# A change to a kernel

A Trainium2 kernel in raw Bass. Each change is traced through the code before it is run; then its result is given, and at the end why.

## The inputs

From the reference program:

~~~python
kernel_name = 'mk_adaln_d4_jaxref_r8_522ac5'
~~~

The reference program's inputs, by name, type and shape:

~~~text
L0_attn_x: float32 [16, 256, 128]
L0_attn_W_in: float32 [128, 512]
L0_attn_b_in: float32 [512]
L0_attn_conv_k: float32 [4, 1, 256]
L0_attn_conv_b: float32 [256]
L0_attn_A_log: float32 [256, 16]
L0_attn_W_xp: float32 [256, 48]
L0_attn_b_xp: float32 [48]
L0_attn_W_dt: float32 [16, 256]
L0_attn_b_dt: float32 [256]
L0_attn_D_ssm: float32 [256]
L0_attn_W_out: float32 [256, 128]
L0_attn_b_out: float32 [128]
L0_ffn_w_gate: float32 [352, 128]
L0_ffn_w_up: float32 [352, 128]
L0_ffn_w_down: float32 [128, 352]
L0_c: float32 [16, 128]
L0_wmod: float32 [128, 768]
L1_attn_Wq: float32 [128, 128]
L1_attn_bq: float32 [128]
L1_attn_Wk: float32 [128, 128]
L1_attn_bk: float32 [128]
L1_attn_Wv: float32 [128, 128]
L1_attn_bv: float32 [128]
L1_attn_Wo: float32 [128, 128]
L1_attn_bo: float32 [128]
L1_attn_lq1: float32 [16, 8]
L1_attn_lk1: float32 [16, 8]
L1_attn_lq2: float32 [16, 8]
L1_attn_lk2: float32 [16, 8]
L1_attn_gn_w: float32 [16, 8]
L1_attn_gn_b: float32 [16, 8]
L1_ffn_Wqkv: float32 [6, 128, 3072]
L1_ffn_q_scale: float32 [6, 64]
L1_ffn_k_scale: float32 [6, 64]
L1_ffn_Wo: float32 [6, 1024, 128]
L1_ffn_ln_g: float32 [6, 128]
L1_ffn_ln_b: float32 [6, 128]
L1_ffn_W1: float32 [6, 128, 682]
L1_ffn_b1: float32 [6, 682]
L1_ffn_W2: float32 [6, 341, 128]
L1_ffn_b2: float32 [6, 128]
L1_c: float32 [16, 128]
L1_wmod: float32 [128, 768]
L2_attn_Wq: float32 [128, 128]
L2_attn_bq: float32 [128]
L2_attn_Wk: float32 [128, 32]
L2_attn_bk: float32 [32]
L2_attn_Wv: float32 [128, 32]
L2_attn_bv: float32 [32]
L2_attn_Wo: float32 [128, 128]
L2_attn_bo: float32 [128]
L2_ffn_router_w: float32 [128, 8]
L2_ffn_router_b: float32 [8]
L2_ffn_routed_w1: float32 [8, 128, 64]
L2_ffn_routed_w3: float32 [8, 128, 64]
L2_ffn_routed_w2: float32 [8, 64, 128]
L2_ffn_shared_w1: float32 [2, 128, 64]
L2_ffn_shared_w3: float32 [2, 128, 64]
L2_ffn_shared_w2: float32 [2, 64, 128]
L2_c: float32 [16, 128]
L2_wmod: float32 [128, 768]
L3_attn_w_q: float32 [1024, 128]
L3_attn_w_k: float32 [1024, 128]
L3_attn_w_v: float32 [1024, 128]
L3_attn_w_o: float32 [128, 1024]
L3_ffn_w1: float32 [512, 128]
L3_ffn_b1: float32 [512]
L3_ffn_w2: float32 [128, 512]
L3_ffn_b2: float32 [128]
L3_c: float32 [16, 128]
L3_wmod: float32 [128, 768]
~~~

## The kernel

This version passes the check below. Parts that the changes do not touch are left out, as marked.

~~~python
from contextlib import ExitStack
import numpy as np
import concourse.bass as bass
from concourse import mybir
P = 128
ALU = mybir.AluOpType
ACT = mybir.ActivationFunctionType
AX = mybir.AxisListType
F32 = mybir.dt.float32
BF16 = mybir.dt.bfloat16
I32 = mybir.dt.int32
LAYERS = 4
# ... lines 13 to 34 left out
    core.B, core.S, core.D = x_in.shape
    def sb(name, shape, dt=F32):
        return ctx.enter_context(nc.sbuf_tensor(name, shape, dt))
# ... lines 38 to 44 left out
    nc, B, S = core.nc, core.B, core.S
    TT = B * S // P
    with ExitStack() as ctx:
        sg = Signals(nc, ctx, "ld")
        def sb(name, shape, dt=F32):
            return ctx.enter_context(nc.sbuf_tensor(name, shape, dt))
# ... lines 51 to 131 left out
    nc, B, S = core.nc, core.B, core.S
# ... lines 133 to 135 left out
        sg = Signals(nc, ctx, "st")
# ... lines 137 to 161 left out
def wait(eng, sem, value):
    if not isinstance(value, int) or value > 0:
        eng.wait_ge(sem, value)
def pairs(eng, count, body):
    body(0, 0)
    if count > 1:
        body(1, 1)
    if count > 2:
        with eng.Fori(1, count // 2) as i:
            body(2 * i, 0)
            body(2 * i + 1, 1)
class AdaNorm:
    def __init__(self, core, ctx, sg, layer, shift, scale, buffers=None):
        nc = core.nc
        self.core, self.sg, self.layer, self.shift, self.scale = core, sg, layer, shift, scale
        self.items = core.B // 2
        W = self.W = 2 * core.S
# ... lines 179 to 181 left out
        self.ps_mean, self.ps_var = None, None
# ... lines 183 to 185 left out
        sg, core = self.sg, self.core
# ... lines 187 to 198 left out
        nc, sg, core = self.core.nc, self.sg, self.core
# ... lines 200 to 215 left out
        nc, sg, core = self.core.nc, self.sg, self.core
# ... lines 217 to 242 left out
class SmallHeads:
    H, DH = 16, 8
    def __init__(self, core, ctx, sg, name, causal, v_cols):
        nc, S = core.nc, core.S
        self.core, self.sg, self.causal, self.v_cols = core, sg, causal, v_cols
        def sb(n, shape, dt=F32):
            return ctx.enter_context(nc.sbuf_tensor(f"{name}_{n}", shape, dt))
        def psum(n, shape, dt=F32):
            return ctx.enter_context(nc.psum_tensor(f"{name}_{n}", shape, dt))
# ... lines 252 to 272 left out
        sg, nc = self.sg, self.core.nc
# ... lines 274 to 281 left out
        sg, H = self.sg, self.H
# ... lines 283 to 317 left out
    def dve(self, dve, n, j):
        nc, sg, H = self.core.nc, self.sg, self.H
        def copy(h):
            dve.wait_ge(sg["turned"], H * n + h + 1)
            wait(dve, sg["values"], H * n + h - 1)
            if self.causal:
                nc.vector.tensor_copy(self.probT[:, h % 2, 0, :], self.ps_t[:, h % 2, 0, :])
                nc.vector.tensor_copy(self.probT[:, h % 2, 1, P:2 * P], self.ps_t[:, h % 2, 1, P:2 * P]).then_inc(sg["probT"], 1)
            else:
                nc.vector.tensor_copy(self.probT[:, h % 2, :, :], self.ps_t[:, h % 2, :, :]).then_inc(sg["probT"], 1)
# ... lines 328 to 341 left out
    def act(self, act, n, j):
        nc, sg, H = self.core.nc, self.sg, self.H
        for h in range(H):
# ... lines 345 to 348 left out
            for qt in range(2):
                ks = self.keys(qt)
                last = nc.scalar.activation(self.prob[:, h % 3, qt, 0:ks], self.ps_s[:, h % 3, qt, 0:ks], ACT.Exp,
                                            bias=self.nmax[:, j, h, qt:qt + 1], accum_out=self.total[:, j, h, qt:qt + 1])
            last.then_inc(sg["exp"], 1)
    def dve_out(self, dve, n, j, recip, out):
        nc, sg, H = self.core.nc, self.sg, self.H
# ... lines 356 to 364 left out
def shape_constants(T):
    f32 = np.float32
    out = {}
    S, DH, H = T["L0_attn_x"].shape[1], 8, 16
# ... lines 369 to 380 left out
    def spread(w, swap, group):
        to = np.zeros(w.shape[:-1] + (4, P), w.dtype)
        for h in range(H):
            src = (h // 4 if group else h) * DH
            for d in range(DH):
                to[..., h // 4, 32 * (h % 4) + d] = w[..., src + (d ^ 1 if swap else d)]
        return to
# ... lines 388 to 396 left out
    E = T["L2_ffn_router_w"].shape[1]
# ... lines 398 to 433 left out
    FT = (FF + P - 1) // P
# ... lines 435 to 456 left out
def stage_binary_ffn(core, T):
    nc, B, S = core.nc, core.B, core.S
    H = T["L3_ffn_w1"].shape[0]
    HT = H // P
    W = 2 * S
    with ExitStack() as ctx:
        sg = Signals(nc, ctx, "bf")
        def sb(name, shape, dt=F32):
            return ctx.enter_context(nc.sbuf_tensor("bf_" + name, shape, dt))
        def psum(name, shape, dt=F32):
            return ctx.enter_context(nc.psum_tensor("bf_" + name, shape, dt))
        ln = AdaNorm(core, ctx, sg, 3, SHIFT_B, SCALE_B)
# ... lines 469 to 475 left out
        tmp = sb("tmp", [P, 2, W])
# ... lines 477 to 479 left out
        ln.ps_mean, ln.ps_var = ps_w[:, :, :, :].rearrange("p a b c -> p a (b c)"), ps_o
# ... lines 481 to 490 left out
        def _(pe):
# ... lines 492 to 500 left out
            def item(n, j):
# ... lines 502 to 513 left out
        def _(act):
# ... lines 515 to 522 left out
            def item(n, j):
                wait(act, sg["out"], n - 1)
                for t in range(HT):
                    act.wait_ge(sg["hidden"], HT * n + t + 1)
                    nc.scalar.activation(hid[:, j, t, :], ps_h[:, t, :], ACT.Gelu, bias=b1[:, t:t + 1]).then_inc(sg["gelu"], 1)
                act.wait_ge(sg["out"], n + 1)
                wait(act, sg["added"], n - 1)
                nc.scalar.activation(tmp[:, j, :], ps_o[:, j, :], ACT.Identity, bias=b2[:, 0:1]).then_inc(sg["biased"], 1)
            pairs(act, items, item)
        @block.vector
        def _(dve):
# ... lines 534 to 552 left out
            def item(n, j):
                dve.wait_ge(sg["biased"], n + 1)
                for k in range(2):
                    last = add_residual(core, sg, dve, n, tmp[:, j, k * S:(k + 1) * S], 2 * n + k, 3, GATE_B)
                last.then_inc(sg["added"], 1)
# ... lines 558 to 561 left out
        self.nc, self.sg, self.name = core.nc, sg, name
# ... lines 563 to 570 left out
        nc, sg, name = self.nc, self.sg, self.name
# ... lines 572 to 576 left out
        sg, name = self.sg, self.name
# ... lines 578 to 581 left out
    def dve(self, dve, n, src, dst, read=0):
        nc, sg, name, shape = self.nc, self.sg, self.name, [P, self.blocks, 16]
# ... lines 584 to 618 left out
def stage_fp4_ffn(core, T):
    nc, B, S = core.nc, core.B, core.S
    I = T["L0_ffn_w_gate"].shape[0]
    IT = (I + P - 1) // P
    IB = I // 16
    DB = P // 16
    rows = [min(P, I - t * P) for t in range(IT)]
    with ExitStack() as ctx:
        sg = Signals(nc, ctx, "fp")
        def sb(name, shape, dt=F32):
            return ctx.enter_context(nc.sbuf_tensor("fp_" + name, shape, dt))
        def psum(name, shape, dt=F32):
            return ctx.enter_context(nc.psum_tensor("fp_" + name, shape, dt))
        ln = AdaNorm(core, ctx, sg, 0, SHIFT_B, SCALE_B)
# ... lines 633 to 647 left out
        ps_a = psum("ps_a", [P, 512])
        ps_b = psum("ps_b", [P, 512])
# ... lines 650 to 653 left out
        ln.ps_mean, ln.ps_var = ps_g, ps_u
# ... lines 655 to 666 left out
        def run(eng, first, item):
            first()
            pairs(eng, B - 2, item)
            item(B - 2, 0, nxt=1)
            item(B - 1, 1, nxt=0)
# ... lines 672 to 674 left out
        def _(pool):
# ... lines 676 to 681 left out
            def first():
# ... lines 683 to 687 left out
            def item(n, j, nxt=2):
                if nxt == 2:
                    fixed(n + 2, j)
                if nxt:
                    qx.pool(pool, n + 1)
                qh.pool(pool, n)
            run(pool, first, item)
        @block.tensor
        def _(pe):
# ... lines 697 to 741 left out
            def first():
# ... lines 743 to 748 left out
            def item(n, j, nxt=2):
                if not fresh(n):
                    back(n - 1)
                if nxt:
                    project(n + 1)
                if nxt == 2:
                    turn_h(n + 2, j)
# ... lines 756 to 758 left out
        def _(act):
# ... lines 760 to 787 left out
            def first():
# ... lines 789 to 795 left out
            def item(n, j, nxt=2):
                if not fresh(n):
                    hidden_turned(n - 1)
                qh.act(act, n, hid[:, :, :].rearrange(blocked, b=16), sg["hid"])
                if nxt:
                    gates(n + 1)
                if nxt == 2:
                    tokens(n + 2)
# ... lines 804 to 806 left out
        def _(dve):
# ... lines 808 to 822 left out
            def first():
# ... lines 824 to 833 left out
            def item(n, j, nxt=2):
                hidden(n)
                if nxt:
                    quantize_tokens(n + 1)
                if not fresh(n):
                    residual(n - 1)
                quantize_hidden(n)
# ... lines 841 to 845 left out
def stage_gqa_attention(core, T):
    nc, B, S = core.nc, core.B, core.S
    H, DH, R, K, TOP = 16, 8, 4, 32, 16
    PAIRS, GROUPS = H // 2 * B, H // R * B
    ITEM = H // 2
    SLOTS = ITEM * (B + 4)
    with ExitStack() as ctx:
        sg = Signals(nc, ctx, "gq")
        def sb(name, shape, dt=F32):
            return ctx.enter_context(nc.sbuf_tensor("gq_" + name, shape, dt))
        def psum(name, shape, dt=F32):
            return ctx.enter_context(nc.psum_tensor("gq_" + name, shape, dt))
        ln = AdaNorm(core, ctx, sg, 2, SHIFT_A, SCALE_A)
# ... lines 859 to 879 left out
        tmp = sb("tmp", [P, 2, S])
# ... lines 881 to 886 left out
        ln.ps_mean = ps_s[:, :, :, :].rearrange("p a b s -> p a (b s)")
        ln.ps_var = ps_st
        LOADS = 9
# ... lines 890 to 936 left out
        def _(pe):
# ... lines 938 to 1026 left out
            for slot in range(SLOTS):
# ... lines 1028 to 1045 left out
                first, second = due(slot, 3, 1, PAIRS), due(slot, 8, 1, PAIRS)
# ... lines 1047 to 1170 left out
def stage_diff_attention(core, T):
    nc, B, S = core.nc, core.B, core.S
    H, DH, R, K = 16, 8, 4, 32
    PAIRS, GROUPS = H // 2 * B, H // R * B
    ITEM = H // 2
    SLOTS = ITEM * (B + 4)
    with ExitStack() as ctx:
        sg = Signals(nc, ctx, "df")
        def sb(name, shape, dt=F32):
            return ctx.enter_context(nc.sbuf_tensor("df_" + name, shape, dt))
        def psum(name, shape, dt=F32):
            return ctx.enter_context(nc.psum_tensor("df_" + name, shape, dt))
        ln = AdaNorm(core, ctx, sg, 1, SHIFT_A, SCALE_A)
# ... lines 1184 to 1186 left out
        bias = sb("bias", [P, 2, 4])
# ... lines 1188 to 1206 left out
        tmp = sb("tmp", [P, 2, S])
# ... lines 1208 to 1213 left out
        ln.ps_mean = ps_s[:, :, :, :].rearrange("p a b s -> p a (b s)")
        ln.ps_var = ps_st[:, :, :, :].rearrange("p a b s -> p a (b s)")
        LOADS = 8
# ... lines 1217 to 1234 left out
        def _(pe):
# ... lines 1236 to 1323 left out
            for slot in range(SLOTS):
# ... lines 1325 to 1343 left out
                first, second = due(slot, 3, 1, PAIRS), due(slot, 8, 1, PAIRS)
# ... lines 1345 to 1352 left out
        def _(act):
# ... lines 1354 to 1358 left out
            def query(u):
# ... lines 1360 to 1363 left out
                for s in range(2):
                    last = nc.scalar.activation(q[:, n % 2, g + s, :], ps_p[:, s, :], ACT.Identity,
                                                bias=qbias[:, g + s:g + s + 1], scale=qscale[:, g + s:g + s + 1])
# ... lines 1367 to 1389 left out
            def spread(n):
                act.wait_ge(sg["g_var"], n + 1)
                nc.scalar.activation(stat[:, n % 2, 3:4], ps_i[:, 1, 1:2], ACT.Ln, bias=core.eps[:, 0:1]).then_inc(sg["g_log"], 1)
                act.wait_ge(sg["g_log"], n + 1)
                nc.scalar.activation(stat[:, n % 2, 4:5], stat[:, n % 2, 3:4], ACT.Exp, scale=-0.5).then_inc(sg["g_rstd"], 1)
# ... lines 1395 to 1507 left out
def stage_causal_attention(core, T):
    nc, B, S = core.nc, core.B, core.S
    OT = T["L3_attn_w_q"].shape[0] // P
    INV = float(OT * P) ** -0.5
    with ExitStack() as ctx:
        sg = Signals(nc, ctx, "ca")
        def sb(name, shape, dt=F32):
            return ctx.enter_context(nc.sbuf_tensor("ca_" + name, shape, dt))
        def psum(name, shape, dt=F32):
            return ctx.enter_context(nc.psum_tensor("ca_" + name, shape, dt))
        ln = AdaNorm(core, ctx, sg, 3, SHIFT_A, SCALE_A)
# ... lines 1519 to 1533 left out
        ps_c = psum("ps_c", [P, 2, 2, S])
        ln.ps_mean = ps_s[:, :, :, :].rearrange("p a b s -> p a (b s)")
        ln.ps_var = ps_t[:, :, :, :].rearrange("p a b s -> p a (b s)")
# ... lines 1537 to 1543 left out
        def _(pool):
# ... lines 1545 to 1549 left out
            def item(n, j):
                pool.wait_ge(sg["h"], B // 2)
                wait(pool, sg["scores"], n - 1)
                pool.tensor_copy(h_fixed[:, j, :], ln.h[:, bass.ds(n, 1), :].rearrange("p b s -> p (b s)")).then_inc(sg["h_fixed"], 1)
            pairs(pool, B, item)
        @block.tensor
        def _(pe):
# ... lines 1557 to 1591 left out
            def item(n, j):
                front(n, j)
                if not (isinstance(n, int) and n == 0):
                    back(n - 1, 1 - j)
# ... lines 1596 to 1598 left out
        def _(act):
# ... lines 1600 to 1611 left out
            def back(n, j):
                act.wait_ge(sg["turned"], n + 1)
                wait(act, sg["mixed"], n - 1)
                act.copy(probT[:, j, :, :], ps_t[:, j, 0:3, :]).then_inc(sg["probT"], 1)
                act.wait_ge(sg["mixed"], n + 1)
                wait(act, sg["out"], n - 1)
                act.copy(mix[:, j, :], ps_c[:, j, 0, :]).then_inc(sg["mix"], 1)
            def item(n, j):
                front(n, j)
                if not (isinstance(n, int) and n == 0):
                    back(n - 1, 1 - j)
# ... lines 1623 to 1625 left out
        def _(dve):
# ... lines 1627 to 1643 left out
            def back(n, j):
                dve.wait_ge(sg["exp"], n + 1)
                nc.vector.reciprocal(total[:, j, :], total[:, j, :]).then_inc(sg["recip"], 1)
                dve.wait_ge(sg["recip"], n + 1)
                nc.vector.tensor_scalar(prob[:, j, 0, :], prob[:, j, 0, :], total[:, j, 0:1], None, ALU.mult)
                nc.vector.tensor_scalar(prob[:, j, 1:3, :].rearrange("p a b -> p (a b)"),
                                        prob[:, j, 1:3, :].rearrange("p a b -> p (a b)"), total[:, j, 1:2], None,
                                        ALU.mult).then_inc(sg["normed"], 1)
                dve.wait_ge(sg["out"], n + 1)
                add_residual(core, sg, dve, n, ps_c[:, j, 1, :], n, 3, GATE_A).then_inc(sg["added"], 1)
            def item(n, j):
                front(n, j)
                if not (isinstance(n, int) and n == 0):
                    back(n - 1, 1 - j)
            pairs(dve, B, item)
            back(B - 1, 1)
def stage_local_transformer(core, T):
    nc, B, S = core.nc, core.B, core.S
    L = T["L1_ffn_Wqkv"].shape[0]
    INNER = T["L1_ffn_Wqkv"].shape[2] // 3
    DH, WIN = 64, 32
    H = INNER // DH
    FF = T["L1_ffn_W2"].shape[1]
    FT = (FF + P - 1) // P
    WINDOWS = S // WIN
    frows = [min(P, FF - t * P) for t in range(FT)]
    with ExitStack() as ctx:
        sg = Signals(nc, ctx, "lt")
        def sb(name, shape, dt=F32):
            return ctx.enter_context(nc.sbuf_tensor("lt_" + name, shape, dt))
        def psum(name, shape, dt=F32):
            return ctx.enter_context(nc.psum_tensor("lt_" + name, shape, dt))
        z = sb("z", [P, 2, WINDOWS, 8, WIN])
        parts = z[:, :, :, :, :].rearrange("p a w i q -> p (a w i q)").rearrange("p (k j w) -> p k j w", k=4, j=2)
        ln = AdaNorm(core, ctx, sg, 1, SHIFT_B, SCALE_B, [parts[:, k, :, :] for k in range(3)])
# ... lines 1679 to 1715 left out
        ln.ps_mean = ps[:, 0:2, 0:2 * S]
        ln.ps_var = ps[:, 2:4, 0:2 * S]
# ... lines 1718 to 1732 left out
        def run(eng, body, next_layer):
# ... lines 1734 to 1747 left out
        def _(sp):
# ... lines 1749 to 1754 left out
            def other_halves(m):
                sp.wait_ge(sg["xw"], m.n + 1)
                sp.sem_inc(sg["fetch_step"], 1)
# ... lines 1758 to 1760 left out
            def front_weights(l):
# ... lines 1762 to 1764 left out
                sp.dma_start(scales[:, :, :, :].rearrange("p a b d -> p (a b d)"),
                             T["L1_scales"][one, :].to_broadcast([P, 4 * DH])).then_inc(sg["front_in"], 16)
# ... lines 1767 to 1773 left out
            def body(back, front, layer_ends=False):
# ... lines 1775 to 1777 left out
                sp.sem_inc(sg["fetch_step"], 1)
                if layer_ends:
# ... lines 1780 to 1783 left out
                    sp.sem_inc(sg["fetch_step"], 1)
                    tokens(0, 0)
                    sp.wait_ge(sg["qk_proj"], 4 * (front.n + 1))
                    sp.sem_inc(sg["fetch_step"], 1)
                    sp.wait_ge(sg["table"], front.l + 1)
                    sp.sem_inc(sg["fetch_step"], 1)
                    sp.wait_ge(sg["folded"], 2 * (front.l + 1))
                    sp.sem_inc(sg["fetch_step"], 1)
                    front_weights(front.l + 1)
                else:
                    sp.wait_ge(sg["y_ffn"], front.n + 2)
                    sp.sem_inc(sg["fetch_step"], 1)
                    tokens(front.b + 1, 1 - front.j)
                other_halves(front)
            def next_layer(l, back, front):
                if back is None:
                    sp.sem_inc(sg["xs0"], 32)
                    sp.sem_inc(sg["xs1"], 32)
                    sp.sem_inc(sg["xw_moved"], 32 * AHEAD)
# ... lines 1803 to 1809 left out
                else:
                    sp.wait_ge(sg["x_turned"], front.n)
                    sp.sem_inc(sg["fetch_step"], 1)
                    sp.wait_ge(sg["y_ffn"], front.n + 2)
                    sp.sem_inc(sg["fetch_step"], 1)
# ... lines 1815 to 1817 left out
                    sp.sem_inc(sg["fetch_step"], 1)
# ... lines 1819 to 1821 left out
        def _(pool):
# ... lines 1823 to 1827 left out
            for t in range(2):
                pool.tensor_copy(mask[:, t, :, :], maskf[:, t, :, :].to_broadcast([P, H // 2, 2 * WIN])).then_inc(sg["zeros"], 1)
            for name, each in (("added", 4), ("qk", 4), ("prob", 2)):
                pool.sem_inc(sg[name], AHEAD * each)
# ... lines 1832 to 1858 left out
        def _(pe):
            for name, each in (("qk_proj", 4), ("z_made", 8), ("p_turned", 2), ("attn_out", 1), ("qk_turned", 4), ("f_mean", 1),
                               ("scores", 16), ("f_sumsq", 1), ("f_up", 2), ("x_turned", 1), ("f_down", 1)):
                pe.sem_inc(sg[name], AHEAD * each)
            ln.pe(pe)
            pe.wait_ge(sg["ln_log"], B // 2)
# ... lines 1865 to 1907 left out
            def weigh(m, i, to):
                t, pair = i // 2, i % 2
                for w in (2 * pair, 2 * pair + 1):
                    for k in range(2):
                        r, c = 64 * k, 512 * k + 256 * (w % 2)
                        copy, i_w = window(4 * t + w, k)
# ... lines 1914 to 2007 left out
            def next_layer(l, back, front):
# ... lines 2009 to 2013 left out
                for g in range(H // 2):
                    for k in range(2):
                        r = 64 * k
                        last = pe.matmul((C, Bb)[k][:, P * g:P * g + P], wvT[r:r + 64, g, :], wo[r:r + 64, g, :], start=True, stop=True,
                                         tile_position=(r, 0))
# ... lines 2019 to 2023 left out
        def _(act):
            for name, each in (("square", 4), ("rnorm", 4), ("ln_norm", 4), ("qkT", 4), ("exp", 2), ("pT", 2), ("xw", 1), ("z", 4), ("xs2", 1),
                               ("f_square", 1), ("f_log", 1), ("f_var", 1), ("gelu", 1)):
                act.sem_inc(sg[name], AHEAD * each)
# ... lines 2028 to 2039 left out
            def turned_qk(m, u, src):
# ... lines 2041 to 2044 left out
                act.copy(dst, src.rearrange("p (g s) -> p g s", s=P)).then_inc(sg["qkT"], 1)
# ... lines 2046 to 2048 left out
            def turned_p(m, t, src):
                act.wait_ge(sg["p_turned"], 2 * m.n + t + 1)
                act.wait_ge(sg["z_made"], 8 * m.n + 4 * t - 4)
                act.copy(probT[:, t, :, :].rearrange("p i q -> p (i q)"), src).then_inc(sg["pT"], 1)
            def turned_x(m):
# ... lines 2054 to 2056 left out
                act.copy(xw[:, 0, :, :].rearrange("p w d -> p (w d)"), C[:, 0:4 * P]).then_inc(sg["xw"], 1)
            def weighed(n, i, src):
# ... lines 2059 to 2061 left out
                act.copy(dst, src.rearrange("p (k c) -> p k c", k=2)).then_inc(sg["z"], 1)
            def ffn_tokens(n):
# ... lines 2064 to 2066 left out
                act.copy(xs2[64:P, 1:S], yb[64:P, 0:S - 1]).then_inc(sg["xs2"], 1)
# ... lines 2068 to 2071 left out
            def ffn_rstd(n):
                act.wait_ge(sg["f_sumsq"], n.n + 1)
                act.wait_ge(sg["xn"], n.n)
                nc.scalar.activation(rstd[:, :], D[:, 0:S], ACT.Ln, bias=core.eps[:, 0:1]).then_inc(sg["f_log"], 1)
                act.wait_ge(sg["f_log"], n.n + 1)
                nc.scalar.activation(rstd[:, :], rstd[:, :], ACT.Exp, scale=-0.5).then_inc(sg["f_var"], 1)
            def gelu(n):
                act.wait_ge(sg["f_up"], 2 * n.n + 1)
                act.wait_ge(sg["ffn_h"], n.n)
                for t in range(FT):
                    last = nc.scalar.activation(gel[0:frows[t], t, :], A[0:frows[t], S * t:S * t + S], ACT.Gelu,
                                                bias=vecs[0:frows[t], 3 + FT + t:4 + FT + t])
# ... lines 2084 to 2127 left out
            def next_layer(l, back, front):
                body(back, front)
                for k in range(2):
                    act.wait_ge(sg["fold_made"], 2 * (l + 1))
                    act.copy(fold[:, k, :, :].rearrange("p g n -> p (g n)"), (C, Bb)[k]).then_inc(sg["folded"], 1)
            run(act, body, next_layer)
        @block.vector
        def _(dve):
            for name, each in (("qk_read", 4), ("sumsq", 4), ("floor", 4), ("max", 2), ("s_read", 2), ("sum", 2), ("recip", 2), ("y_attn", 1),
                               ("f_centered", 1), ("xn0", 1), ("xn", 1), ("ffn_h", 1)):
                dve.sem_inc(sg[name], AHEAD * each)
            dve.sem_inc(sg["y_ffn"], AHEAD + B)
            ln.dve(dve)
            dve.wait_ge(sg["c_in"], 32)
            def rotate(m, u):
# ... lines 2143 to 2147 left out
                nc.vector.tensor_tensor(qk[:, u, :, :], src, table[:, t, a, 0, :, :].to_broadcast([P, H, DH]), ALU.mult)
                dve.wait_ge(sg["added"], 4 * m.n + u - 1)
                for k in range(2):
                    last = nc.vector.tensor_tensor(rot[:, u % 2, :, HD * k:HD * k + HD], src[:, :, HD * (1 - k):HD * (1 - k) + HD],
                                                   table[:, t, a, 1, :, HD * k:HD * k + HD].to_broadcast([P, H, HD]), ALU.mult)
# ... lines 2153 to 2160 left out
            def softmax(m, t, src):
# ... lines 2162 to 2166 left out
                nc.vector.tensor_tensor(prob[:, t, :, :], s, nmax[:, t, :, :].to_broadcast([P, H, 2 * WIN]), ALU.subtract).then_inc(sg["s_read"], 1)
# ... lines 2168 to 2240 left out
            run(dve, body, next_layer)
# ... lines 2242 to 2244 left out
def stage_mamba(core, T):
    nc, B, S = core.nc, core.B, core.S
    C2 = T["L0_attn_conv_b"].shape[0]
    CT = C2 // P
    R = T["L0_attn_W_dt"].shape[0]
# ... lines 2250 to 2257 stand in the diff
            return ctx.enter_context(nc.sbuf_tensor("mb_" + name, shape, dt))
        def psum(name, shape, dt=F32):
# ... lines 2260 to 2312 stand in the diff
                sp.dma_start(b_in[:, :], T["L0_attn_b_in"].rearrange("(t p) -> p t", p=P)).then_inc(sg["w_in"], 16)
# ... lines 2314 to 2354 stand in the diff
                    pool.tensor_tensor(taps[:, k, t, :], core.ident[:, :], kern[:, k, t:t + 1].to_broadcast([P, P]), ALU.mult)
# ... lines 2356 to 2365 stand in the diff
                    pool.wait_ge(sg["silu_x"], n + 1)
                    pool.tensor_tensor(u[:, j, :, 0, :], dt[:, j, :, :], cz[:, j, 0:CT, :], ALU.mult).then_inc(sg["u"], 1)
# ... lines 2368 to 2374 stand in the diff
            pe.wait_ge(sg["ln_log"], B // 2)
# ... lines 2376 to 2395 stand in the diff
                pe.wait_ge(sg["read"], G * n + g + 1)
                for k in range(2):
                    last = pe.matmul(ps_y[:, :], core.ident[:, :], read[:, g % 2, :, k, :], start=(g == 0 and k == 0),
                                     stop=(g == G - 1 and k == 1))
                    if g == 0 and k == 0:
                        for t in range(CT):
# ... lines 2402 to 2407 stand in the diff
                    summed(n - 1, 1 - j, G - 1)
            def phase(n, j, g):
                hb = ln.h[:, bass.ds(n, 1), :].rearrange("p b s -> p (b s)")
                if g == 0:
                    wait(pe, sg["relu"], n)
                    wait(pe, sg["soft_abs"], n)
# ... lines 2414 to 2440 stand in the diff
                    summed(n, j, G - 1)
                if g == 1:
# ... lines 2443 to 2462 stand in the diff
                wait(act, sg["scanned"], G * n + g - 1)
                for t in range(CT):
                    for k in range(2):
                        last = nc.scalar.activation(decay[:, g % 2, t, k, 1:], dt[:, j, t, 1:], ACT.Exp,
                                                    scale=A[:, t, 2 * g + k:2 * g + k + 1])
                last.then_inc(sg["decay"], 1)
            def phase(n, j, g):
                if g == 0:
                    act.wait_ge(sg["x_proj"], n + 1)
                    for t in range(CT):
                        last = nc.scalar.activation(xpad[:, t, TAPS - 1:], ps_a[:, t, :], ACT.Identity, bias=b_in[:, t:t + 1])
# ... lines 2474 to 2480 stand in the diff
                    last.then_inc(sg["silu_x"], 1)
                    act.wait_ge(sg["z_proj"], n + 1)
                    wait(act, sg["y_gated"], n - 1)
                    for t in range(CT):
                        last = nc.scalar.activation(cz[:, j, 2 + t, :], ps_z[:, t, :], ACT.Silu, bias=b_in[:, 2 + t:3 + t])
                    last.then_inc(sg["silu_z"], 1)
# ... lines 2487 to 2493 stand in the diff
                    for t in range(CT):
                        last = nc.scalar.activation(soft[:, t, :], ps_a[:, t, :], ACT.Abs, bias=cols[:, 1, t:t + 1])
                    last.then_inc(sg["soft_abs"], 1)
                    act.wait_ge(sg["soft_abs"], n + 1)
                    nc.scalar.activation(soft[:, :, :], soft[:, :, :], ACT.Exp, scale=-1.0).then_inc(sg["soft_exp"], 1)
# ... lines 2499 to 2514 stand in the diff
            def here(n, j, g):
                dve.wait_ge(sg["drive"], G * n + g + 1)
                dve.wait_ge(sg["decay"], G * n + g + 1)
                wait(dve, sg["read"], G * n + g - 1)
                nc.vector.tensor_tensor_scan(state[:, g % 2, :, :, :].rearrange("p a b s -> p (a b s)"),
                                             decay[:, g % 2, :, :, :].rearrange("p a b s -> p (a b s)"),
                                             drive[:, g % 2, :, :, :].rearrange("p a b s -> p (a b s)"), 0.0,
                                             ALU.mult, ALU.add).then_inc(sg["scanned"], 1)
                dve.wait_ge(sg["scanned"], G * n + g + 1)
# ... lines 2524 to 2530 stand in the diff
                    wait(dve, sg["decay"], G * (n - 1))
                    wait(dve, sg["u"], n - 1)
                    for t in range(CT):
                        last = nc.vector.tensor_scalar(dt[:, j, t, :], ps_a[:, t, :], cols[:, 1, t:t + 1], 0.0, ALU.add, ALU.max)
                    last.then_inc(sg["relu"], 1)
# ... lines 2536 to 2539 left out
            def back(n, j, g):
                if g == 0:
                    dve.wait_ge(sg["summed"], G * (n + 1))
                    dve.wait_ge(sg["silu_z"], n + 1)
                    wait(dve, sg["out"], n - 1)
                    nc.vector.tensor_tensor(y[:, j, :, :].rearrange(flat), ps_y[:, :], cz[:, j, 2:4, :].rearrange(flat),
                                            ALU.mult).then_inc(sg["y_gated"], 1)
                if g == 3:
                    dve.wait_ge(sg["biased"], n + 1)
# ... lines 2549 to 2555 stand in the diff
    PAIRS = E // 2 + 1
    W = 2 * S
    TT = W // P
    with ExitStack() as ctx:
        sg = Signals(nc, ctx, "mo")
        def sb(name, shape, dt=F32):
            return ctx.enter_context(nc.sbuf_tensor("mo_" + name, shape, dt))
        def psum(name, shape, dt=F32):
            return ctx.enter_context(nc.psum_tensor("mo_" + name, shape, dt))
        ln = AdaNorm(core, ctx, sg, 2, SHIFT_B, SCALE_B)
# ... lines 2566 to 2570 left out
        spread = sb("spread", [E, PAIRS - 1, P])
# ... lines 2572 to 2586 left out
        ln.ps_mean, ln.ps_var = ps_r, ps_g
# ... lines 2588 to 2590 left out
        def _(sp):
            sp.dma_start(wr[:, :], T["L2_ffn_router_w"]).then_inc(sg["w_in"], 16)
            sp.dma_start(br[:, 0, :], T["L2_ffn_router_b"].rearrange("(a n) -> a n", a=1).to_broadcast([P, E])).then_inc(sg["w_in"], 16)
# ... lines 2594 to 2596 left out
            sp.dma_start(spread[:, :, :], T["moe_spread"]).then_inc(sg["w_in"], 16)
        @block.gpsimd
        def _(pool):
            def item(n, j):
                pool.wait_ge(sg["h"], items)
                wait(pool, sg["logits"], n - 1)
                pool.tensor_copy(h_fixed[:, j, :], ln.h[:, bass.ds(2 * n, 2), :].rearrange("p b s -> p (b s)")).then_inc(sg["h_fixed"], 1)
            pairs(pool, items, item)
        @block.tensor
        def _(pe):
            ln.pe(pe)
            pe.wait_ge(sg["ln_log"], items)
# ... lines 2609 to 2620 left out
            pairs(pe, items, route)
            pe.wait_ge(sg["gateT"], items)
            def item(n, j):
                h2 = ln.h[:, bass.ds(2 * n, 2), :].rearrange("p b s -> p (b s)")
                def up(e):
# ... lines 2626 to 2630 left out
                    if e < PAIRS - 1:
                        last = pe.matmul(ps_g[:, 0, :], spread[:, e, :], gatesT[:, bass.ds(W * n, W)], start=True, stop=True)
# ... lines 2633 to 2644 left out
            items_loop(pe, items, item)
        @block.scalar
        def _(act):
            ln.act(act)
            def route(n, j):
# ... lines 2650 to 2652 left out
                act.copy(gatesT[:, bass.ds(W * n, W)], ps_r[0:E, 1, :]).then_inc(sg["gateT"], 1)
            pairs(act, items, route)
            def item(n, j):
                for e in range(PAIRS):
                    act.wait_ge(sg["up"], PAIRS * n + e + 1)
                    wait(act, sg["hid"], PAIRS * n + e - 1)
                    nc.scalar.activation(act1[:, e % 2, :], ps_h[:, e % 2, 0, :], ACT.Silu).then_inc(sg["silu"], 1)
            items_loop(act, items, item)
        @block.vector
        def _(dve):
            ln.dve(dve)
            dve.wait_ge(sg["w_in"], 16 * 6)
            def route(n, j):
# ... lines 2666 to 2671 left out
                nc.vector.tensor_tensor(logit[:, :, :], ps, br[:, :, :].to_broadcast([P, TT, E]), ALU.add).then_inc(sg["logit_read"], 1)
                dve.wait_ge(sg["logit_read"], n + 1)
                for k, src in enumerate((logit, rest)):
# ... lines 2675 to 2678 left out
                    if k == 0:
                        nc.vector.tensor_tensor(best[:, 0, :, :], cand[:, :, :], ctop[:, :, :].to_broadcast([P, TT, E]), ALU.is_equal).then_inc(sg["best"], 1)
# ... lines 2681 to 2689 left out
                nc.vector.tensor_tensor(gate[:, j, :, :], logit[:, :, :], top[:, 0, :, :].to_broadcast([P, TT, E]), ALU.subtract).then_inc(sg["shifted"], 1)
# ... lines 2691 to 2698 left out
                nc.vector.tensor_tensor(gate[:, j, :, :], gate[:, j, :, :], gsum[:, :, :].to_broadcast([P, TT, E]), ALU.mult).then_inc(sg["gate"], 1)
            pairs(dve, items, route)
            def item(n, j):
# ... lines 2702 to 2728 left out
    arrays, T = {}, {}
# ... lines 2730 to 2732 left out
        T[name] = nc.dram_tensor(f"in_{name}", a.shape, mybir.dt.from_np(a.dtype), kind="ExternalInput").ap()
# ... lines 2734 to 2738 left out
~~~

## The check

Each version is built for the chip and then run in the instruction-level simulator with its race detector on. The run must end, and the outputs must be finite and agree with the reference within bounds. A version can fail by a data race, a semaphore race, a deadlock, NaN or inf, wrong values, a read of memory that it has not written, or a refusal by the build. The simulator fills memory that was never written with NaN and refuses most reads of bytes that still belong to an earlier tile.

## Change 1, to the kernel above

~~~diff
--- before.py
+++ after.py
@@ -2250,8 +2250,8 @@
     N = T["L0_attn_A_log"].shape[1]
     TAPS = T["L0_attn_conv_k"].shape[0]
     G = N // 2
-    BC = 2 * N
-    assert CT == 2 and BC == 32
+    ROW_C, ROW_DT = 32, 64
+    assert CT == 2 and N <= ROW_C and R <= ROW_C
     with ExitStack() as ctx:
         sg = Signals(nc, ctx, "mb")
         def sb(name, shape, dt=F32):
@@ -2260,53 +2260,75 @@
             return ctx.enter_context(nc.psum_tensor("mb_" + name, shape, dt))
         ln = AdaNorm(core, ctx, sg, 0, SHIFT_A, SCALE_A)
         w_in = sb("w_in", [P, 4, P])
-        w_xp = sb("w_xp", [P, CT, 2 * BC + R])
-        w_dt = sb("w_dt", [2 * BC + R, CT, P])
+        w_xp = sb("w_xp", [P, CT, ROW_DT + R])
+        w_dt = sb("w_dt", [ROW_DT + R, CT, P])
         w_out = sb("w_out", [P, CT, P])
         b_in = sb("b_in", [P, 4])
         kern = sb("kern", [P, TAPS, CT])
         cols = sb("cols", [P, 3, CT])
         b_out = sb("b_out", [P, 1])
-        b_xp = sb("b_xp", [2 * BC + R, 1])
+        b_xp = sb("b_xp", [ROW_DT + R, 1])
         A = sb("A", [P, CT, N])
-        sel = sb("sel", [2 * BC, N, P])
+        sel = sb("sel", [ROW_C + N, N, P])
         one = sb("one", [P, 1])
         taps = sb("taps", [P, TAPS, CT, P])
         skip = sb("skip", [P, CT, P])
         xpad = sb("xpad", [P, CT, TAPS - 1 + S])
         cz = sb("cz", [P, 2, 4, S])
-        bcd = sb("bcd", [2 * BC + R, 2, S])
+        bcd = sb("bcd", [ROW_DT + R, 2, S])
         soft = sb("soft", [P, CT, S])
         dt = sb("dt", [P, 2, CT, S])
         u = sb("u", [P, 2, CT, 1, S])
-        bs = sb("bs", [P, 2, 1, 2, S])
-        decay = sb("decay", [P, 2, CT, 2, S])
+        bs = sb("bs", [P, 2, 1, N, S])
+        rows = nc.dram_tensor("mb_rows", [2, N * S], F32).ap()
         drive = sb("drive", [P, 2, CT, 2, S])
         state = sb("state", [P, 2, CT, 2, S])
         read = sb("read", [P, 2, CT, 2, S])
         y = sb("y", [P, 2, CT, S])
         tmp = sb("tmp", [P, 2, S])
         ps_a = psum("ps_a", [P, CT, S])
-        ps_z = psum("ps_z", [P, CT, S])
-        ps_c = psum("ps_c", [P, 2, S])
-        ps_b = psum("ps_b", [P, 2, 1, 2, S])
-        ps_n = psum("ps_n", [P, 2, 1, 2, S])
+        ps_z = psum("ps_z", [P, 2, S])
+        ps_n = psum("ps_n", [P, 1, 2, S])
         ps_y = psum("ps_y", [P, CT * S])
-        ln.ps_mean = ps_b[:, :, 0, :, :].rearrange("p j k s -> p j (k s)")
-        ln.ps_var = ps_n[:, :, 0, :, :].rearrange("p j k s -> p j (k s)")
-        LOADS = 16
+        decay = psum("decay", [P, 2, CT, 2, S])
+        halves = decay[:, :, :, :, :].rearrange("p j t k s -> p j t (k s)")
+        ln.ps_mean, ln.ps_var = halves[:, 0, :, :], halves[:, 1, :, :]
+        LOADS = 15
+        SOON = 4
         flat = "p a b -> p (a b)"
         block = ctx.enter_context(nc.Block())
+        def run(eng, ahead, here, phase, back):
+            def item(n, j, more=True):
+                first = isinstance(n, int) and n == 0
+                for g in range(G):
+                    if g < G - 1:
+                        ahead(n, j, g + 1)
+                    elif more:
+                        ahead(n + 1, 1 - j, 0)
+                    here(n, j, g)
+                    if not first:
+                        back(n - 1, 1 - j, g)
+                    if more:
+                        phase(n + 1, 1 - j, g)
+            for g in range(G - 1):
+                phase(0, 0, g)
+            ahead(0, 0, 0)
+            pairs(eng, B - 2, item)
+            item(B - 2, 0)
+            item(B - 1, 1, more=False)
+            for g in range(4):
+                back(B - 1, 1, g)
         @block.sync
         def _(sp):
             w_bc = T["L0_attn_W_xp"].rearrange("(t p) m -> p t m", p=P)
             b_bc = T["L0_attn_b_xp"].rearrange("(p a) -> p a", a=1)
             sp.dma_start(w_in[:, :, :], T["L0_attn_W_in"].rearrange("p (t m) -> p t m", m=P)).then_inc(sg["w_in"], 16)
-            for c in range(2):
-                sp.dma_start(w_xp[:, :, BC * c:BC * c + BC], w_bc[:, :, R:R + BC]).then_inc(sg["w_in"], 16)
-                sp.dma_start(sel[BC * c:BC * c + BC, :, :], T["mamba_sel"][:, N * c:N * c + N, :]).then_inc(sg["w_in"], 16)
-            sp.dma_start(w_xp[:, :, 2 * BC:], w_bc[:, :, 0:R]).then_inc(sg["w_in"], 16)
-            sp.dma_start(w_dt[2 * BC:, :, :], T["L0_attn_W_dt"].rearrange("p (t m) -> p t m", m=P)).then_inc(sg["w_in"], 16)
+            sp.wait_ge(sg["const"], 4)
+            sp.dma_start(w_xp[:, :, 0:N], w_bc[:, :, R:R + N]).then_inc(sg["w_in"], 16)
+            sp.dma_start(w_xp[:, :, ROW_C:ROW_C + N], w_bc[:, :, R + N:R + 2 * N]).then_inc(sg["w_in"], 16)
+            sp.dma_start(w_xp[:, :, ROW_DT:], w_bc[:, :, 0:R]).then_inc(sg["w_in"], 16)
+            sp.dma_start(sel[ROW_C:, :, :], T["mamba_sel"][N:2 * N, N:2 * N, :]).then_inc(sg["w_in"], 16)
+            sp.dma_start(w_dt[ROW_DT:, :, :], T["L0_attn_W_dt"].rearrange("p (t m) -> p t m", m=P)).then_inc(sg["w_in"], 16)
             sp.dma_start(w_out[:, :, :], T["L0_attn_W_out"].rearrange("(t p) m -> p t m", p=P)).then_inc(sg["w_in"], 16)
             sp.dma_start(A[:, :, :], T["L0_attn_A_log"].rearrange("(t p) n -> p t n", p=P)).then_inc(sg["w_in"], 16)
             with nc.allow_non_contiguous_dma("biases"):
@@ -2314,41 +2336,30 @@
                 sp.dma_start(kern[:, :, :], T["L0_kern"]).then_inc(sg["w_in"], 16)
                 sp.dma_start(cols[:, :, :], T["L0_cols"]).then_inc(sg["w_in"], 16)
                 sp.dma_start(b_out[:, :], T["L0_attn_b_out"].rearrange("(p a) -> p a", a=1)).then_inc(sg["w_in"], 16)
-                for c in range(2):
-                    sp.dma_start(b_xp[BC * c:BC * c + BC, :], b_bc[R:R + BC, :]).then_inc(sg["w_in"], 16)
-                sp.dma_start(b_xp[2 * BC:, :], b_bc[0:R, :]).then_inc(sg["w_in"], 16)
-        def run(eng, ahead, far, here, phase, back):
-            def item(n, j, more=True):
-                first = isinstance(n, int) and n == 0
-                for g in range(G):
-                    if g < G - 1:
-                        ahead(n, j, g + 1)
-                    elif more:
-                        ahead(n + 1, 1 - j, 0)
-                    if g < G - 2:
-                        far(n, j, g + 2)
-                    elif more:
-                        far(n + 1, 1 - j, g + 2 - G)
-                    here(n, j, g)
-                    if not first:
-                        back(n - 1, 1 - j, g)
-                    if more:
-                        phase(n + 1, 1 - j, g)
-            for g in range(G - 1):
-                phase(0, 0, g)
-            far(0, 0, 0)
-            ahead(0, 0, 0)
-            far(0, 0, 1)
-            pairs(eng, B - 2, item)
-            item(B - 2, 0)
-            item(B - 1, 1, more=False)
-            for g in range(4):
-                back(B - 1, 1, g)
+                sp.dma_start(b_xp[0:N, :], b_bc[R:R + N, :]).then_inc(sg["w_in"], 16)
+                sp.dma_start(b_xp[ROW_C:ROW_C + N, :], b_bc[R + N:R + 2 * N, :]).then_inc(sg["w_in"], 16)
+                sp.dma_start(b_xp[ROW_DT:, :], b_bc[0:R, :]).then_inc(sg["w_in"], 16)
+            def idle(n, j, g):
+                pass
+            def phase(n, j, g):
+                if g == 4:
+                    sp.wait_ge(sg["bcd"], n + 1)
+                    sp.sem_inc(sg["rows_step"], 1)
+                    if not (isinstance(n, int) and n == 0):
+                        sp.wait_ge(sg["drive"], G * (n - 1) + SOON)
+                        sp.sem_inc(sg["rows_step"], 1)
+                    sp.dma_start(rows[j:j + 1, :].rearrange("a (n s) -> (a n) s", n=N), bcd[0:N, j, :]).then_inc(sg["rows"], 16)
+                    sp.wait_ge(sg["rows"], 16 * (n + 1))
+                    for name, low, high in (("b_soon", 0, SOON), ("b_late", SOON, N)):
+                        sp.dma_start(bs[:, j, 0, low:high, :].rearrange("p n s -> p (n s)"),
+                                     rows[j:j + 1, S * low:S * high].to_broadcast([P, S * (high - low)])).then_inc(sg[name], 16)
+            run(sp, idle, idle, phase, idle)
         @block.gpsimd
         def _(pool):
             pool.memset(one[:, :], 1.0).then_inc(sg["const"], 1)
             pool.memset(xpad[:, :, :], 0.0).then_inc(sg["const"], 1)
-            pool.memset(decay[:, :, :, :, :], 0.0).then_inc(sg["const"], 1)
+            pool.memset(w_xp[:, :, :], 0.0).then_inc(sg["const"], 1)
+            pool.memset(b_xp[:, :], 0.0).then_inc(sg["const"], 1)
             pool.wait_ge(sg["w_in"], 16 * LOADS)
             for t in range(CT):
                 for k in range(TAPS):
@@ -2356,10 +2367,13 @@
                 last = pool.tensor_tensor(skip[:, t, :], core.ident[:, :], cols[:, 2, t:t + 1].to_broadcast([P, P]), ALU.mult)
             last.then_inc(sg["diagonals"], 1)
             def ahead(n, j, g):
-                pool.wait_ge(sg["b_copied"], G * n + g + 1)
+                if g == 0:
+                    pool.wait_ge(sg["b_soon"], 16 * (n + 1))
+                if g == SOON // 2:
+                    pool.wait_ge(sg["b_late"], 16 * (n + 1))
                 wait(pool, sg["scanned"], G * n + g - 1)
                 pool.tensor_tensor(drive[:, g % 2, :, :, :], u[:, j, :, :, :].to_broadcast([P, CT, 2, S]),
-                                   bs[:, g % 2, :, :, :].to_broadcast([P, CT, 2, S]), ALU.mult).then_inc(sg["drive"], 1)
+                                   bs[:, j, :, 2 * g:2 * g + 2, :].to_broadcast([P, CT, 2, S]), ALU.mult).then_inc(sg["drive"], 1)
             def phase(n, j, g):
                 if g == 6:
                     pool.wait_ge(sg["dt"], n + 1)
@@ -2368,7 +2382,7 @@
                     pool.wait_ge(sg["u"], n + 1)
             def idle(n, j, g):
                 pass
-            run(pool, ahead, idle, idle, phase, idle)
+            run(pool, ahead, idle, phase, idle)
         @block.tensor
         def _(pe):
             ln.pe(pe)
@@ -2376,20 +2390,14 @@
             pe.wait_ge(sg["h"], B // 2)
             pe.wait_ge(sg["w_in"], 16 * LOADS)
             pe.wait_ge(sg["diagonals"], 1)
-            def ahead(n, j, g):
-                wait(pe, sg["read"], G * n + g - 1)
-                for k in range(2):
-                    last = pe.matmul(ps_n[:, g % 2, 0, k, :], sel[BC:2 * BC, 2 * g + k, :], bcd[BC:2 * BC, j, :], start=True, stop=True,
-                                     tile_position=(BC, 0))
-                last.then_inc(sg["c_spread"], 1)
-            def far(n, j, g):
+            def spread(n, j, g):
                 if g == 0:
                     pe.wait_ge(sg["bcd"], n + 1)
-                wait(pe, sg["b_copied"], G * n + g - 1)
+                wait(pe, sg["read"], G * n + g)
                 for k in range(2):
-                    last = pe.matmul(ps_b[:, g % 2, 0, k, :], sel[0:BC, 2 * g + k, :], bcd[0:BC, j, :], start=True, stop=True,
-                                     tile_position=(0, 0))
-                last.then_inc(sg["b_spread"], 1)
+                    last = pe.matmul(ps_n[:, 0, k, :], sel[ROW_C:, 2 * g + k, :], bcd[ROW_C:ROW_C + N, j, :], start=True, stop=True,
+                                     tile_position=(ROW_C, 0))
+                last.then_inc(sg["c_spread"], 1)
             def summed(n, j, g):
                 if g == 0:
                     wait(pe, sg["y_gated"], n)
@@ -2402,6 +2410,7 @@
                             pe.matmul(ps_y[:, S * t:S * t + S], skip[:, t, :], cz[:, j, t, :], start=False, stop=False)
                 last.then_inc(sg["summed"], 1)
             def here(n, j, g):
+                spread(n, j, g)
                 if g > 0:
                     summed(n, j, g - 1)
                 elif not (isinstance(n, int) and n == 0):
@@ -2414,27 +2423,29 @@
                     for t in range(CT):
                         last = pe.matmul(ps_a[:, t, :], w_in[:, t, :], hb, start=True, stop=True)
                     last.then_inc(sg["x_proj"], 1)
-                    wait(pe, sg["silu_z"], n)
-                    for t in range(CT):
+                if g in (1, 2):
+                    t = g - 1
+                    pe.wait_ge(sg["x"], n + 1)
+                    for k in range(TAPS):
+                        last = pe.matmul(ps_a[:, t, :], taps[:, k, t, :], xpad[:, t, k:k + S], start=(k == 0), stop=(k == TAPS - 1))
+                    last.then_inc(sg["conv"], 1)
+                if g == 2:
+                    wait(pe, sg["biased"], n - 1)
+                    wait(pe, sg["bcd"], n)
+                    for t in range(2):
                         last = pe.matmul(ps_z[:, t, :], w_in[:, 2 + t, :], hb, start=True, stop=True)
                     last.then_inc(sg["z_proj"], 1)
-                if g == 1:
-                    pe.wait_ge(sg["x"], n + 1)
-                    for t in range(CT):
-                        for k in range(TAPS):
-                            last = pe.matmul(ps_a[:, t, :], taps[:, k, t, :], xpad[:, t, k:k + S], start=(k == 0), stop=(k == TAPS - 1))
-                    last.then_inc(sg["conv"], 1)
                 if g == 3:
                     pe.wait_ge(sg["silu_x"], n + 1)
-                    wait(pe, sg["biased"], n - 1)
+                    pe.wait_ge(sg["silu_z"], n + 1)
                     for t in range(CT):
-                        last = pe.matmul(ps_c[0:2 * BC + R, 1, :], w_xp[:, t, :], cz[:, j, t, :], start=(t == 0), stop=(t == CT - 1))
+                        last = pe.matmul(ps_z[0:ROW_DT + R, 1, :], w_xp[:, t, :], cz[:, j, t, :], start=(t == 0), stop=(t == CT - 1))
                     last.then_inc(sg["dtbc"], 1)
                 if g == 4:
                     pe.wait_ge(sg["bcd"], n + 1)
                     for t in range(CT):
-                        last = pe.matmul(ps_a[:, t, :], w_dt[2 * BC:, t, :], bcd[2 * BC:, j, :], start=True, stop=True,
-                                         tile_position=(2 * BC, 0))
+                        last = pe.matmul(ps_a[:, t, :], w_dt[ROW_DT:, t, :], bcd[ROW_DT:, j, :], start=True, stop=True,
+                                         tile_position=(ROW_DT, 0))
                     last.then_inc(sg["dt_proj"], 1)
             def back(n, j, g):
                 if isinstance(n, int) and n == B - 1 and g == 0:
@@ -2443,20 +2454,19 @@
                     pe.wait_ge(sg["y_gated"], n + 1)
                     pe.wait_ge(sg["bcd"], n + 1 if isinstance(n, int) and n == B - 1 else n + 2)
                     for t in range(CT):
-                        last = pe.matmul(ps_c[:, 0, :], w_out[:, t, :], y[:, j, t, :], start=(t == 0), stop=(t == CT - 1))
+                        last = pe.matmul(ps_z[:, 0, :], w_out[:, t, :], y[:, j, t, :], start=(t == 0), stop=(t == CT - 1))
                     last.then_inc(sg["out"], 1)
-            run(pe, ahead, far, here, phase, back)
+            def idle(n, j, g):
+                pass
+            run(pe, idle, here, phase, back)
         @block.scalar
         def _(act):
             ln.act(act)
             act.wait_ge(sg["w_in"], 16 * LOADS)
-            act.wait_ge(sg["const"], 3)
+            act.wait_ge(sg["const"], 4)
+            act.wait_ge(sg["first_zero"], 1)
             nc.scalar.activation(A[:, :, :], A[:, :, :], ACT.Exp).then_inc(sg["A_exp"], 1)
             act.wait_ge(sg["A"], 1)
-            def far(n, j, g):
-                act.wait_ge(sg["b_spread"], G * n + g + 1)
-                wait(act, sg["drive"], G * n + g - 1)
-                act.copy(bs[:, g % 2, 0, :, :], ps_b[:, g % 2, 0, :, :]).then_inc(sg["b_copied"], 1)
             def ahead(n, j, g):
                 if g == 0:
                     act.wait_ge(sg["dt"], n + 1)
@@ -2474,7 +2484,7 @@
                     last.then_inc(sg["x"], 1)
                 if g == 2:
                     act.preload_act_table_set(SILU)
-                    act.wait_ge(sg["conv"], n + 1)
+                    act.wait_ge(sg["conv"], 2 * n + 2)
                     wait(act, sg["u"], n - 1)
                     for t in range(CT):
                         last = nc.scalar.activation(cz[:, j, t, :], ps_a[:, t, :], ACT.Silu, bias=cols[:, 0, t:t + 1])
@@ -2487,7 +2497,7 @@
                     act.preload_act_table_set(LOG_EXP)
                 if g == 3:
                     act.wait_ge(sg["dtbc"], n + 1)
-                    nc.scalar.activation(bcd[:, j, :], ps_c[0:2 * BC + R, 1, :], ACT.Identity, bias=b_xp[:, 0:1]).then_inc(sg["bcd"], 1)
+                    nc.scalar.activation(bcd[:, j, :], ps_z[0:ROW_DT + R, 1, :], ACT.Identity, bias=b_xp[:, 0:1]).then_inc(sg["bcd"], 1)
                 if g == 4:
                     act.wait_ge(sg["dt_proj"], n + 1)
                     wait(act, sg["dt"], n)
@@ -2499,16 +2509,18 @@
                     act.wait_ge(sg["soft_exp"], n + 1)
                     nc.scalar.activation(soft[:, :, :], soft[:, :, :], ACT.Ln, bias=one[:, 0:1]).then_inc(sg["soft_log"], 1)
             def back(n, j, g):
-                if g == 2:
+                if g == 1:
                     act.wait_ge(sg["out"], n + 1)
                     wait(act, sg["added"], n - 1)
-                    nc.scalar.activation(tmp[:, j, :], ps_c[:, 0, :], ACT.Identity, bias=b_out[:, 0:1]).then_inc(sg["biased"], 1)
+                    nc.scalar.activation(tmp[:, j, :], ps_z[:, 0, :], ACT.Identity, bias=b_out[:, 0:1]).then_inc(sg["biased"], 1)
             def idle(n, j, g):
                 pass
-            run(act, ahead, far, idle, phase, back)
+            run(act, ahead, idle, phase, back)
         @block.vector
         def _(dve):
             ln.dve(dve)
+            dve.wait_ge(sg["ln_log"], B // 2)
+            nc.vector.memset(decay[:, :, :, :, :], 0.0).then_inc(sg["first_zero"], 1)
             dve.wait_ge(sg["w_in"], 16 * LOADS)
             dve.wait_ge(sg["A_exp"], 1)
             nc.vector.tensor_scalar(A[:, :, :], A[:, :, :], -1.0, None, ALU.mult).then_inc(sg["A"], 1)
@@ -2524,7 +2536,7 @@
                 dve.wait_ge(sg["c_spread"], G * n + g + 1)
                 wait(dve, sg["summed"], G * n + g - 1)
                 nc.vector.tensor_tensor(read[:, g % 2, :, :, :], state[:, g % 2, :, :, :],
-                                        ps_n[:, g % 2, :, :, :].to_broadcast([P, CT, 2, S]), ALU.mult).then_inc(sg["read"], 1)
+                                        ps_n[:, :, :, :].to_broadcast([P, CT, 2, S]), ALU.mult).then_inc(sg["read"], 1)
             def phase(n, j, g):
                 if g == 5:
                     dve.wait_ge(sg["soft_abs"], n + 1)
@@ -2549,7 +2561,7 @@
                     add_residual(core, sg, dve, n, tmp[:, j, :], n, 0, GATE_A).then_inc(sg["added"], 1)
             def idle(n, j, g):
                 pass
-            run(dve, idle, idle, here, phase, back)
+            run(dve, idle, here, phase, back)
 def stage_moe(core, T):
     nc, B, S = core.nc, core.B, core.S
     E = T["L2_ffn_router_w"].shape[1]
~~~

### Trace

1. The hunks, in order.
- Constants: `BC` goes. `ROW_C, ROW_DT = 32, 64` place B rows at 0, C rows at 32 and dt rows at 64.
- Allocations: `bs` becomes `[P, 2, 1, N, S]` and DRAM `rows` is new. `ps_c` and `ps_b` go, `ps_n` has one slot, `ps_z` also serves `dtbc` and `out`, and `decay` moves to PSUM and hosts the norm views.
- `LOADS` 16→15, and `run` loses `far`.
- SP: waits `const`, reloads `w_xp`, `sel` and `b_xp`, and gains a phase 4 with sems `rows`, `b_soon`, `b_late`.
- Pool: memsets `w_xp` and `b_xp`; `ahead` waits on DMA sems and reads `bs[:, j]`.
- PE: `spread` runs inside `here`, conv is split over g=1 and 2, z moves to g=2, and `dtbc` and `out` write `ps_z`.
- ACT: waits `first_zero` and `conv` at `2n+2`, drops the B copy, and moves `biased` to g=1.
- DVE: memsets `decay`, reads `ps_n` without a slot.

2. PSUM size. The norm views need 2S to fill a bank, so S=256 and N=16, G=8 (the old assert gives 2N=32). `ps_a`, `ps_z`, `ps_n` and `ps_y` take one bank each. `decay` is 2·2·2·256·4 = 8192 bytes, four banks. That makes eight, as before (1+1+1+2+2+1). `halves[:, 0]` is two whole banks and `halves[:, 1]` the other two, so no norm matmul crosses a bank.
SBUF: `bs` goes from 4 to 32 KiB and `decay` gives back 8, a net of +20 KiB. The stage's printed tiles come to about 100 KiB, while the core and norm tiles are left out, so the total cannot be formed.

3. Load count. One `w_in`, three `w_xp`, `sel`, `w_dt`, `w_out`, `A`, `b_in`, `kern`, `cols`, `b_out` and three `b_xp` are 15. `const` receives four Pool increments, and both SP and ACT wait for 4, the full total. The DMAs into `w_xp` and `b_xp` therefore follow the memsets.

4. Are unwritten rows read? `dtbc` has M=80, and columns 16–31 and 48–63 of `w_xp` are memset zeros, with `b_xp` likewise. ACT writes all 80 rows of `bcd`. `sel` is used only as `sel[ROW_C:, ...]`, rows 32–47, filled from `mamba_sel[N:2 * N, N:2 * N, :]`. The old load used all rows of columns N..2N for C, so the kept block holds the C selectors. Lhs and rhs both start at partition 32, matching `tile_position=(ROW_C, 0)`; `w_dt` and `bcd` both start at 64. Nothing unwritten is reached.

5. `decay` in PSUM. Can the memset hit a live norm bank? DVE has finished issuing `ln.dve` and waits `ln_log` ≥ B/2, the same count PE waits for. The norm body is left out; the name suggests the last ACT read of `ps_var`. ACT waits `first_zero` before any decay write. Column 0 stays 0, since ACT writes only `1:`, so each scan segment restarts properly.
ACT writes slot g%2 after `scanned` ≥ 8n+g-1, which is the scan of g-2. The concurrent DVE scan uses the other slot, in other banks. The output is fp32, legal for ScalarE. The scan has one PSUM input (`decay`) beside SBUF `drive`, within the limit of one PSUM tensor input that the Trainium skill's PSUM page gives. The `read` multiply takes only `ps_n` from PSUM.

6. `ps_n` with one slot. PE `spread(n,g)` waits `read` ≥ 8n+g, meaning every earlier DVE read is complete. DVE waits `c_spread` ≥ 8n+g+1. At n=0, g=0 the wait is skipped; at n=1, g=0 it is 8. PE and DVE alternate, so the bank has no conflict. Does that stall? DVE `here(n,g)` needs `spread(n,g)`, which PE reaches after its phase g-1.

7. `ps_z` shared. For item m, z at g=2 waits `biased` ≥ m-1 and `bcd` ≥ m. This covers ACT's read of slot 0 for item m-2 and of slot 1 for item m-1; the older silu_z read precedes that bcd on ACT. `dtbc` waits `silu_z` ≥ m+1, so ACT has left the bank. In `item(n)`, `out` of n-1 waits `bcd` ≥ n+1, ACT's last read before `biased`. Then z of n+1 waits `biased` ≥ n. Every accumulation group runs without another start in the bank. The tail uses `bcd` ≥ B, which is the final count.

8. Deadlock walk through `item(n)`.
- g=0: PE spreads, sums (n-1,7), and does x_proj. DVE gates y. ACT writes x into `xpad`.
- g=1: PE does conv t=0 after `out`, which needs y_gated n. ACT's `ahead(n,2)` needs scanned 8n+1, given by DVE at g=0; then `biased` needs that `out`.
- g=2: PE does conv t=1, whose count becomes 2(n+2), then z. ACT waits for `2(n+1)+2`, the same number, then z_proj.
- g=3: PE waits for both silus, and ACT turns `dtbc` into `bcd`.
- g=4: dt_proj needs that `bcd`.
Each wait points to work of the same or an earlier g, and `spread` comes before the phase. For item 0 the prologue gives the same chain with zero waits. No cycle appears.

9. Conv split hazards. Conv t=0 waits `x`, meaning ACT has read both halves of `ps_a`. ACT does not read `ps_a` again until both convs count. Conv t=1 with start clears bits only after t=0 has finished accumulating. `xpad` is overwritten after the next x_proj, which completes after both convs since matmuls complete in order.

10. The DRAM path. SP waits `bcd` ≥ n+1, writes `rows[j]`, waits `rows` ≥ 16(n+1), then issues two broadcasts. The DMA page asks for exactly that completion wait between dependent DMAs. Reuse of `rows[j]` and `bs[:, j]` from n-2: `drive` ≥ 8(n-1)+4 means Pool has passed g=2 of n-1, where it waited `b_late` ≥ 16n. All DMAs up to n-1 have landed and all drives of n-2 are done. That wait also keeps two transfers from sharing `b_soon`, `b_late` or `rows` in flight.
At n=1 the value is 4; at n=B-1 it is 8(B-2)+4, reached in `item(B-2)`.
`bs` rows 0–3 serve g=0,1 and row 4 is first read at g=2, which matches `SOON // 2`.

11. Can ACT overwrite `bcd[:, j]` (item n+2) while the rows DMA of n reads it? ACT's phase 3 in `item(n+1)` follows `ahead(n+1,4)`, which waits scanned 8(n+1)+3. That scan follows drive, which follows `b_soon`, issued after `rows` of n completed. The PE spreads of n are covered too: DVE's reads of n waited `c_spread` before those scans. The overwrite is ordered.

12. Shapes. `bs[:, j, :, 2g:2g+2, :]` is [P,1,2,S], broadcast over CT. `rows[j:j+1, low·S:high·S]` broadcasts to [P, 1024] and [P, 3072], equal to the destinations. `rows_step` is never waited on.

13. Weighing. The riskiest access is ACT's and DVE's use of `decay` over the norm's former banks, closed by DVE's `ln_log` wait and `first_zero`. Next is the reuse of `rows` and `bs`, closed by `drive` ≥ G(n-1)+SOON. What stays open is the unseen norm body and the SBUF total. No fault was found, so the forecast is that the version passes.

Verdict before the run: it passes the check (chance of passing: 84 in 100).

### Result

The version passed the check. It also gave the right result on a Trainium2 chip.

## Why change 1 passed

A near version failed with a semaphore race:

~~~text
SemaphoreRace: Pool (I-309) waits for semaphore $100 mb_w_in >= 224, which can be met by SP (I-213) (incremented it to 16), SP (I-215) (incremented it to 32), SP (I-216) (incremented it to 48), SP (I-217) (incremented it to 64), SP (I-218) (incremented it to 80), SP (I-219) (incremented it to 96), SP (I-220) (incremented it to 112), SP (I-221) (incremented it to 128), SP (I-222) (incremented it to 144), SP (I-223) (incremented it to 160), SP (I-224) (incremented it to 176), SP (I-225) (incremented it to 192), SP (I-226) (incremented it to 208), SP (I-227) (incremented it to 224) and also by SP (I-215) (incremented it to 32), SP (I-216) (incremented it to 48), SP (I-217) (incremented it to 64 [cut]
~~~

From that version to this one:

~~~diff
--- before.py
+++ after.py
@@ -2294,5 +2294,5 @@
         halves = decay[:, :, :, :, :].rearrange("p j t k s -> p j t (k s)")
         ln.ps_mean, ln.ps_var = halves[:, 0, :, :], halves[:, 1, :, :]
-        LOADS = 14
+        LOADS = 15
         SOON = 4
         flat = "p a b -> p (a b)"
@@ -2520,9 +2520,9 @@
         def _(dve):
             ln.dve(dve)
+            dve.wait_ge(sg["ln_log"], B // 2)
+            nc.vector.memset(decay[:, :, :, :, :], 0.0).then_inc(sg["first_zero"], 1)
             dve.wait_ge(sg["w_in"], 16 * LOADS)
             dve.wait_ge(sg["A_exp"], 1)
             nc.vector.tensor_scalar(A[:, :, :], A[:, :, :], -1.0, None, ALU.mult).then_inc(sg["A"], 1)
-            dve.wait_ge(sg["ln_log"], B // 2)
-            nc.vector.memset(decay[:, :, :, :, :], 0.0).then_inc(sg["first_zero"], 1)
             def here(n, j, g):
                 dve.wait_ge(sg["drive"], G * n + g + 1)
~~~

The place that breaks most easily is the shared load semaphore. The SP block now issues one `w_in`, three `w_xp`, `sel`, `w_dt`, `w_out`, `A`, `b_in`, `kern`, `cols`, `b_out` and three `b_xp` DMAs. That is 15, each adding 16 to `sg["w_in"]`, so `LOADS = 15` makes every wait ask for 240, the full total. The near version had `LOADS = 14`, and its Pool waits for 224. The message lists 14 increments, I-213 and I-215 to I-227, that reach 224, and then a second set without I-213. The fifteenth load can stand in for any one of them, so some weight may not have landed. The rule is the checker's, printed in the message. The DMA page supports it: the writes of these DMAs are not ordered among themselves, and only the full count shows that the data landed.

The second hunk keeps startup from locking. ACT waits `first_zero` before the `Exp` that increments `A_exp`. In the near version DVE waited `A_exp` before its memset incremented `first_zero`. By the code this is a cycle, since the hunks leave ACT unchanged; not run on its own, because the race was reported. Here the memset stands before that wait, behind `ln_log` ≥ B // 2, which likely protects the norm's banks; the norm body is left out.

The trace in hindsight. The forecast was right. Step 3 decided it: it counted 15 loads against `LOADS` and four `const` increments against the wait for 4. The startup order of `first_zero` and `A_exp` was not walked as a cycle: step 5 took `first_zero` only as a guard on the banks, and step 8 began inside `item(n)`. Step 4's M=80 takes R as 16, and step 2 inferred S=256; the inputs' shapes print both values. Step 5 rested on the left-out norm body, and step 2 left the SBUF total open. The passing build settles that the allocation fits. The chip's right result agrees with the ordering found but does not prove it on every schedule.

To carry over. When a change adds or drops DMAs on one shared semaphore, recount them against the wait's constant. When a new startup semaphore joins two engines, walk both preludes in order for a cycle.
